# Rebalancing of softmax and layer-norm work across the Scalar, Vector and GpSimd streams of the pipelined attention step

A Trainium2 kernel in raw Bass, reviewed for correctness before it was run.

## The reference

~~~python
import numpy as np
import jax
import jax.numpy as jnp
def _softmax(x, axis=-1):
    return jax.nn.softmax(x, axis=axis)
def _gelu(x):
    return jax.nn.gelu(x, approximate=True)
def _silu(x):
    return jax.nn.silu(x)
def _sigmoid(x):
    return jax.nn.sigmoid(x)
def _layernorm(x, axis=-1, eps=1e-05):
    m = jnp.mean(x, axis=axis, keepdims=True)
    v = jnp.var(x, axis=axis, keepdims=True)
    return (x - m) / jnp.sqrt(v + eps)
def _scatter_add(tgt, idx, src, axis=0):
    return tgt.at[idx].add(src)
def _segment_sum(src, seg, n):
    return jax.ops.segment_sum(src, seg, n)
kernel_name = 'mk_vit_tower_cls_d1_tok_img256_r4_b2dc70'
def setup_inputs(seed: int=0):
    np.random.seed(seed)
    _w = jnp.asarray
    def _rec_inputs():
        import jax
        import jax.numpy as jnp
        _rk = jax.random.key(seed)
        x = -0.00016672 + 0.999947 * jax.random.normal(jax.random.fold_in(_rk, 1), (128, 3, 224, 224), jnp.float32)
        cls_tok = 0.02 * jax.random.normal(jax.random.fold_in(_rk, 5), (1, 1, 64), jnp.float32)
        return (x, cls_tok)
    x, cls_tok = _rec_inputs()
    def _L0_tok_setup():
        import jax, jax.numpy as jnp
        import numpy as np
        PATCH = 16
        key = jax.random.key(seed)
        k1, k2, k3 = jax.random.split(key, 3)
        B, C, H, Wd = (64, 3, 96, 96)
        E = 64
        pdim = PATCH * PATCH * C
        x = jax.random.normal(k1, (B, C, H, Wd), dtype=jnp.float32)
        W = jax.random.normal(k2, (E, pdim), dtype=jnp.float32) * pdim ** (-0.5)
        b = jax.random.normal(k3, (E,), dtype=jnp.float32) * 0.01
        return {'x': x, 'W': W, 'b': b}
    _L0_tok_all = _L0_tok_setup()
    _L0_tok_in = {k: v for k, v in _L0_tok_all.items() if k in ('W', 'b')}
    del _L0_tok_all
    def _L0_attn_setup():
        import jax, jax.numpy as jnp
        import numpy as np
        key = jax.random.key(seed)
        k1, k2, k3 = jax.random.split(key, 3)
        d = 64
        x = jax.random.normal(k1, (8, 512, d), dtype=jnp.float32)
        Wq = jax.random.normal(k2, (d, d), dtype=jnp.float32) * d ** (-0.5)
        Wk = jax.random.normal(k3, (d, d), dtype=jnp.float32) * d ** (-0.5)
        return {'x': x, 'Wq': Wq, 'Wk': Wk}
    _L0_attn_all = _L0_attn_setup()
    _L0_attn_in = {k: v for k, v in _L0_attn_all.items() if k in ('Wq', 'Wk')}
    del _L0_attn_all
    def _L0_ffn_setup():
        import jax, jax.numpy as jnp
        import numpy as np
        E = 8
        K = 2
        D = 64
        H = 128
        DOUT = 64
        EPS = 1e-05
        key = jax.random.key(seed)
        ks = jax.random.split(key, 9)
        s = 0.02
        return {'x': jax.random.normal(ks[0], (4, 2048, D), jnp.float32), 'gamma': 1.0 + 0.05 * jax.random.normal(ks[1], (D,), jnp.float32), 'beta': 0.05 * jax.random.normal(ks[2], (D,), jnp.float32), 'Wr': 0.01 * jax.random.normal(ks[3], (D, E), jnp.float32), 'br': jnp.zeros((E,), jnp.float32), 'W1': s * jax.random.normal(ks[4], (E, D, H), jnp.float32), 'b1': s * jax.random.normal(ks[5], (E, H), jnp.float32), 'W2': s * jax.random.normal(ks[6], (E, H, DOUT), jnp.float32), 'b2': s * jax.random.normal(ks[7], (E, DOUT), jnp.float32)}
    _L0_ffn_all = _L0_ffn_setup()
    _L0_ffn_in = {k: v for k, v in _L0_ffn_all.items() if k in ('gamma', 'beta', 'Wr', 'br', 'W1', 'b1', 'W2', 'b2')}
    del _L0_ffn_all
    return {'x': x, 'cls_tok': cls_tok, 'L0_tok_W': _L0_tok_in['W'], 'L0_tok_b': _L0_tok_in['b'], 'L0_attn_Wq': _L0_attn_in['Wq'], 'L0_attn_Wk': _L0_attn_in['Wk'], 'L0_ffn_gamma': _L0_ffn_in['gamma'], 'L0_ffn_beta': _L0_ffn_in['beta'], 'L0_ffn_Wr': _L0_ffn_in['Wr'], 'L0_ffn_br': _L0_ffn_in['br'], 'L0_ffn_W1': _L0_ffn_in['W1'], 'L0_ffn_b1': _L0_ffn_in['b1'], 'L0_ffn_W2': _L0_ffn_in['W2'], 'L0_ffn_b2': _L0_ffn_in['b2']}
def reference(x, cls_tok, L0_tok_W, L0_tok_b, L0_attn_Wq, L0_attn_Wk, L0_ffn_gamma, L0_ffn_beta, L0_ffn_Wr, L0_ffn_br, L0_ffn_W1, L0_ffn_b1, L0_ffn_W2, L0_ffn_b2):
    import jax
    import jax.numpy as jnp
    def _L0_tok_ref(x, W, b):
        import jax, jax.numpy as jnp
        import numpy as np
        PATCH = 16
        B, C, H, Wd = x.shape
        p = PATCH
        nH, nW = (H // p, Wd // p)
        patches = x.reshape(B, C, nH, p, nW, p)
        patches = patches.transpose(0, 2, 4, 1, 3, 5)
        patches = patches.reshape(B, nH * nW, C * p * p)
        return jnp.einsum('bnk,ek->bne', patches, W) + b
    def _L0_attn_ref(x, Wq, Wk):
        import jax, jax.numpy as jnp
        import numpy as np
        d = x.shape[-1]
        scale = d ** (-0.5)
        q = jnp.einsum('bnd,ed->bne', x, Wq)
        k = jnp.einsum('bnd,ed->bne', x, Wk)
        sim = jnp.einsum('bid,bjd->bij', q, k) * scale
        attn = jax.nn.softmax(sim, axis=-1)
        out = jnp.einsum('bij,bjd->bid', attn, x)
        return out
    def _L0_ffn_ref(x, gamma, beta, Wr, br, W1, b1, W2, b2):
        import jax, jax.numpy as jnp
        import numpy as np
        E = 8
        K = 2
        D = 64
        H = 128
        DOUT = 64
        EPS = 1e-05
        mu = jnp.mean(x, axis=-1, keepdims=True)
        var = jnp.mean(jnp.square(x - mu), axis=-1, keepdims=True)
        xn = (x - mu) * jax.lax.rsqrt(var + EPS) * gamma + beta
        logits = jnp.einsum('bsd,de->bse', xn, Wr) + br
        top_vals, top_idx = jax.lax.top_k(logits, K)
        w = jax.nn.softmax(top_vals, axis=-1)
        w_full = jnp.einsum('bsk,bske->bse', w, jax.nn.one_hot(top_idx, E, dtype=w.dtype))
        y = jnp.zeros(x.shape[:-1] + (DOUT,), x.dtype)
        for e in range(E):
            h = jax.nn.gelu(jnp.einsum('bsd,dh->bsh', xn, W1[e]) + b1[e], approximate=False)
            y_e = jnp.einsum('bsh,hd->bsd', h, W2[e]) + b2[e]
            y = y + y_e * w_full[..., e, None]
        return y
    h = _L0_tok_ref(x, L0_tok_W, L0_tok_b)
    h = jnp.concatenate([jnp.broadcast_to(cls_tok, (h.shape[0], 1, h.shape[2])), h], axis=1)
    h = h + _L0_attn_ref(_layernorm(h, axis=-1), L0_attn_Wq, L0_attn_Wk)
    h = h + _L0_ffn_ref(_layernorm(h, axis=-1), L0_ffn_gamma, L0_ffn_beta, L0_ffn_Wr, L0_ffn_br, L0_ffn_W1, L0_ffn_b1, L0_ffn_W2, L0_ffn_b2)
    return h
_drawn_inputs = setup_inputs
def setup_inputs(seed=0):
    import zlib
    import numpy as np
    out = dict(_drawn_inputs(seed))
    spreads = {'L0_ffn_br': (0.0, 0.365)}
    factors = {'cls_tok': 3.915,
     'L0_tok_b': 3.084,
     'L0_ffn_gamma': 8.0,
     'L0_ffn_beta': 8.0,
     'L0_ffn_Wr': 6.459,
     'L0_ffn_W1': 4.409,
     'L0_ffn_b1': 8.0,
     'L0_ffn_W2': 4.367,
     'L0_ffn_b2': 11.761}
    for name, (base, spread) in spreads.items():
        noise = np.random.default_rng([zlib.crc32(name.encode()), seed]).standard_normal(out[name].shape)
        drawn = base * np.exp(spread * noise) if base else spread * noise
        out[name] = jnp.asarray(drawn.astype(out[name].dtype))
    for name, factor in factors.items():
        out[name] = (out[name] * factor).astype(out[name].dtype)
    return out
~~~

## The kernel before

This version passed the check below.

Parts that the change does not touch are left out, as marked.

~~~python
import concourse.bass as bass
from concourse import mybir
from contextlib import ExitStack
def vit_block_program(nc, x, tok_w, columns, wq, wk, w1, b1, wr, br, w2, b2, mats, selectors, priority, out):
    f32 = mybir.dt.float32
    f32r = mybir.dt.float32r
    ALU = mybir.AluOpType
    ACT = mybir.ActivationFunctionType
    AX = mybir.AxisListType
    P = 128
    NQ = x.shape[0]
    KC = x.shape[2]
    PATCHES = x.shape[4] // 2
    N = PATCHES + 1
    T = 2 * N
    D = P // 2
    E = w1.shape[1]
    C = (N + 1) // 2
    START = (0, N - C)
    ROWS = (N - C, C)
    EPS = 1e-5
    CHUNKS = 4
    S = 4 * E
    BANK = 512
    ctx = ExitStack()
    with ctx:
        def sb(name, shape, dt=f32):
            return ctx.enter_context(nc.sbuf_tensor(name, shape, dt))
        def sem(name):
            return ctx.enter_context(nc.semaphore(name))
# ... lines 31 to 61 left out
        banks = [ctx.enter_context(nc.psum_tensor(f"bank{b}", [P, BANK], f32)) for b in range(8)]
# ... lines 63 to 74 left out
        xc2 = sb("xc2", [P, T])
        xn2 = sb("xn2", [P, T])
        stat1 = sb("stat1", [P, T])
        stat2 = sb("stat2", [P, T])
        sq1_hi, sq1_lo, sq2_hi, sq2_lo = (sb(name, [P, T], f32r) for name in ("sq1_hi", "sq1_lo", "sq2_hi", "sq2_lo"))
        xn = [sb(f"xn{p}", [P, T]) for p in range(2)]
# ... lines 81 to 87 left out
        WIDE = [C, CHUNKS, 2, E]
# ... lines 89 to 113 left out
        var1_done, var2_done = sem("var1_done"), sem("var2_done")
        log1_ready, log2_ready = sem("log1_ready"), sem("log2_ready")
        rstd1_ready, rstd2_ready = sem("rstd1_ready"), sem("rstd2_ready")
        xn_ready = sem("xn_ready")
        z_done, z_ready = sem("z_done"), sem("z_ready")
        xnT_done, xnT_ready = sem("xnT_done"), sem("xnT_ready")
        s_done = sem("s_done")
        nmax_ready = sem("nmax_ready")
        exp_done = sem("exp_done")
        rsum_ready = sem("rsum_ready")
        probs_ready = [sem("probs_ready0"), sem("probs_ready1")]
        pT_done = sem("pT_done")
        pT_ready = [sem("pT_ready0"), sem("pT_ready1")]
        pv_done = sem("pv_done")
        h1_ready = sem("h1_ready")
        xn2_ready = sem("xn2_ready")
        xn2_kept = sem("xn2_kept")
        logits_done = sem("logits_done")
        logits_ready = sem("logits_ready")
        router_vec = sem("router_vec")
        exp_gap_ready = sem("exp_gap_ready")
        router_pool = sem("router_pool")
        VEC = 15
        POOL = 3
        def stages(t):
            return [0 <= t + d < NQ for d in (2, 1, 0, -1, -2)]
        ALL = [True] * 5
        PEELED_END = NQ - 2
        EMBED = (range(0, 2), range(2, 3), range(3, 4), range(4, KC))
# ... lines 143 to 154 left out
        with ExitStack() as pixels:
            xt = [pixels.enter_context(nc.sbuf_tensor(f"xt{p}", [P, KC, 2, 2 * PATCHES], f32)) for p in range(2)]
# ... lines 157 to 176 left out
        TURN_WT = E // 2
# ... lines 178 to 187 left out
        with nc.Block() as block:
# ... lines 189 to 213 left out
            def _(pe):
                def set_up():
# ... lines 216 to 221 left out
                    for e in range(E):
                        last = nc.tensor.matmul(b1_bank[:, e:e + 1], w1_sb[0:D, e, :], beta[0:D, :], start=True, stop=True)
                    last.then_inc(setup_mm, 1)
                    pe.wait_ge(setup_vec, SETUP_ATTENTION)
                def embed(c):
                    for half in range(2):
                        last = nc.tensor.matmul(tok_bank[D * half:D * half + D, 0:2 * PATCHES], tok_w_sb[:, c, :],
                                                xt_now[:, c, half, :], start=(c == 0), stop=(c == KC - 1))
                    return last
                def step(t, p, has):
                    nonlocal xt_now
                    emb, ln1, att, ln2, choose = has
                    o = 1 - p
                    xt_now = xt[p]
                    def embedding(part):
# ... lines 237 to 244 left out
                        for c in EMBED[part]:
                            last = embed(c)
                        if part == 3:
                            last.then_inc(tok_done, 1)
                    def scores(k):
                        if k == 0:
                            pe.wait_ge(z_ready, t + 1)
                        wait(pe, exp_done, 4 * t + 2 * k)
                        for c in range(2):
                            s = k * N + START[c]
                            for half in range(2):
                                a, b = D * half, D * half + D
                                last = nc.tensor.matmul(s_bank[half][0:C, c * N:c * N + N], z[p][a:b, s:s + C],
                                                        xn[p][a:b, k * N:k * N + N], start=True, stop=True)
                                if c == 1:
                                    last.then_inc(s_done, 1)
                    def transpose_probs(q):
                        half = q % 2
                        pe.wait_ge(probs_ready[half], 2 * t + q // 2 + 1)
                        wait(pe, pT_ready[half], 2 * t + q // 2)
                        for ic in range(2):
                            for jc in range(2):
                                o0 = jc * N + START[ic]
                                last = nc.tensor.transpose(pT_bank[half][0:C, o0:o0 + C],
                                                           probs[half][:, ic, START[jc]:START[jc] + C],
                                                           identity[0:C, 0:C])
                        last.then_inc(pT_done, 1)
                    def weigh(k):
                        for half in range(2):
# ... lines 274 to 277 left out
                        for jc in range(2):
                            for half in range(2):
                                last = nc.tensor.matmul(pv_bank[D * half:D * half + D, k * N:k * N + N],
                                                        xnT[p][0:ROWS[jc], k, jc, D * half:D * half + D],
                                                        probsT[half][0:ROWS[jc], jc, :],
                                                        start=(jc == 0), stop=(jc == 1))
                        last.then_inc(pv_done, 1)
                    if att:
                        scores(0)
                    if ln1:
                        pe.wait_ge(h_lo_ready, t + 2)
                        wait(pe, logits_ready, t - 1)
# ... lines 290 to 292 left out
                    if emb:
                        embedding(0)
                    if ln2:
                        pe.wait_ge(sq2_lo_ready, t)
                        wait(pe, xnT_ready, last_quad(t + 1))
# ... lines 298 to 300 left out
                    if emb:
                        embedding(1)
                    if att and not ln1:
                        scores(1)
                    if att:
                        transpose_probs(0)
                    if ln1:
                        pe.wait_ge(sq1_lo_ready, t + 2)
                        wait(pe, log2_ready, t)
                        nc.tensor.matmul(var_bank[:, 0:T], mean_r[:, :], sq1_hi[:, :], start=True, stop=False)
                        nc.tensor.matmul(var_bank[:, 0:T], mean_r[:, :], sq1_lo[:, :], start=False, stop=True)\
                            .then_inc(var1_done, 1)
                    if att:
                        if ln1:
                            scores(1)
                        transpose_probs(1)
                    if emb:
                        embedding(2)
                    if ln1:
                        pe.wait_ge(xn_ready, t + 2)
                        nc.tensor.matmul(var_bank[:, 0:T], qk_block[:, :], xn[o][:, :], start=True, stop=True)\
# ... lines 322 to 326 left out
                    if att:
                        transpose_probs(2)
                        transpose_probs(3)
                    if ln1:
                        pe.wait_ge(z_ready, t + 2)
                        for k in range(2):
                            for jc in range(2):
                                s = k * N + START[jc]
                                c0 = (2 * k + jc) * P
                                last = nc.tensor.transpose(var_bank[0:C, c0:c0 + P], xn[o][:, s:s + C], identity)
                        last.then_inc(xnT_done, 1)
                    if ln2:
                        pe.wait_ge(xn2_ready, t)
                        wait(pe, xn_ready, last_quad(t + 2))
                        wait(pe, xc1_ready, last_quad(t + 2))
                        if not ln1:
                            wait(pe, logits_ready, t - 1)
                        for n in range(CHUNKS):
                            s = (n // 2) * N + START[n % 2]
                            last = nc.tensor.matmul(xc_bank[0:C, 2 * E * n:2 * E * n + 2 * E], xn2[:, s:s + C],
                                                    wr_block[:, :], start=True, stop=True)
                        last.then_inc(logits_done, 1)
                    if att:
                        weigh(1)
# ... lines 351 to 364 left out
                def spread_weights(u, p, e, has_next):
                    if e == 0:
                        pe.wait_ge(wT_ready, u + 1)
                    if e == TURN_WT + 1 and has_next:
                        pe.wait_ge(wT_ready, u + 2)
                    elif e == TURN_WT:
# ... lines 371 to 375 left out
                def second_layer(u, p, e):
                    pe.wait_ge(gelu_ready, 16 * u + 2 * e + 2)
                    wait(pe, weighted_ready, 8 * u + e - 1)
                    for half in range(2):
                        last = nc.tensor.matmul(y_bank[e % 2][D * half:D * half + D, 0:T], w2_sb[:, e, :],
                                                gelu[e % 4][half][:, :], start=True, stop=True)
                    last.then_inc(y_done, 1)
                def transpose_weights(u, p):
                    pe.wait_ge(w_lo_ready, u + 1)
                    wait(pe, wb_ready, 8 * (u - 1) + TURN_WT - 1)
                    bank = spread_bank[(1 - p + TURN_WT) % 2]
                    for n in range(CHUNKS):
                        s = (n // 2) * N + START[n % 2]
                        last = nc.tensor.transpose(bank[0:S, s:s + C], w_now[p][:, n, :, :, :].rearrange("p a h e -> p (a h e)"),
                                                   identity[0:C, 0:C])
                    last.then_inc(wT_done, 1)
                def quad(u, p, has_next, _):
                    for e in range(0, E, 2):
                        if e == TURN_WT and has_next:
                            transpose_weights(u + 1, 1 - p)
                        for d in range(2):
                            if e + 2 < E:
                                first_layer(u, p, e + 2 + d)
                            elif has_next:
                                first_layer(u + 1, 1 - p, d)
                            spread_weights(u, p, e + d, has_next)
                        for d in range(2):
                            second_layer(u, p, e + d)
                pe.wait_ge(logits_ready, NQ)
                pe.wait_ge(log2_ready, NQ)
                pe.wait_ge(exp_done, 4 * NQ)
                pe.wait_ge(h1_ready, NQ)
                pe.wait_ge(xc2_ready, NQ)
                pe.wait_ge(expert_weights_loaded, 16 * 4)
                transpose_weights(0, 0)
                first_layer(0, 0, 0)
                first_layer(0, 0, 1)
                quads(pe, quad)
            @block.scalar
            def _(act):
                act.preload_act_table_set("natural_log_exp_and_others")
                act.wait_ge(tok_w_loaded, 16 * 2)
                act.wait_ge(setup_vec, SETUP_COLUMNS)
                def step(t, p, has):
                    emb, ln1, att, ln2, choose = has
                    o = 1 - p
                    def exps(q):
                        half = q % 2
                        act.wait_ge(nmax_ready, 4 * t + q + 1)
                        wait(act, pT_done, 4 * t + q - 1)
                        for c in range(2):
                            last = nc.scalar.activation(probs[half][:, c, :], s_bank[half][0:C, c * N:c * N + N],
                                                        ACT.Exp, bias=nmax[:, q, c:c + 1],
                                                        accum_out=psums[:, q, c:c + 1])
                        last.then_inc(exp_done, 1)
                    def take_probsT(q):
                        act.wait_ge(pT_done, 4 * t + q + 1)
                        wait(act, pv_done, 2 * t + q // 2)
                        nc.scalar.copy(probsT[0][:, :, :], pT_bank[0][0:C, 0:T].rearrange("p (c n) -> p c n", c=2))\
                            .then_inc(pT_ready[0], 1)
                    if att:
                        exps(0)
                    if ln1:
                        act.wait_ge(xc1_done, t + 2)
                        wait(act, xn_ready, t + 1)
                        nc.scalar.activation(stat1[:, :], xc_bank[:, 0:T], ACT.Square)
                        nc.scalar.activation(sq1_hi[:, :], xc_bank[:, 0:T], ACT.Square).then_inc(sq1_ready, 1)
                    if att and not ln1:
                        exps(1)
                    if ln2:
                        act.wait_ge(var2_done, t)
                        nc.scalar.activation(stat2[:, :], var_bank[:, 0:T], ACT.Ln, bias=eps2[:, :], scale=1.0 + EPS)\
                            .then_inc(log2_ready, 1)
                    if att and ln1:
                        exps(1)
                    if ln2:
                        act.wait_ge(log2_ready, t)
                        nc.scalar.activation(stat2[:, :], stat2[:, :], ACT.Exp, scale=-0.5)\
                            .then_inc(rstd2_ready, 1)
                    if ln1:
                        act.wait_ge(var1_done, t + 2)
                        nc.scalar.activation(stat1[:, :], var_bank[:, 0:T], ACT.Ln, bias=eps1[:, :])\
                            .then_inc(log1_ready, 1)
                    if ln1:
                        wait(act, xc2_ready, t)
                        nc.scalar.copy(xc1[o][:, :], xc_bank[:, 0:T]).then_inc(xc1_ready, 1)
                    if ln1:
                        act.wait_ge(log1_ready, t + 2)
                        nc.scalar.activation(stat1[:, :], stat1[:, :], ACT.Exp, scale=-0.5)\
                            .then_inc(rstd1_ready, 1)
                    if att:
                        take_probsT(0)
                    if att:
                        exps(2)
                        exps(3)
                    if choose:
                        act.wait_ge(router_vec, VEC * (t - 2) + 12)
                        nc.scalar.activation(exp_gap[:, :, :], gap[:, :, :], ACT.Exp, scale=-1.0)\
                            .then_inc(exp_gap_ready, 1)
                    if att:
                        take_probsT(2)
                    if emb:
                        act.wait_ge(tok_done, t + 3)
                        wait(act, h_kept, t + 1)
                        nc.scalar.activation(h_hi[p][:, :].rearrange("p (k n) -> p k n", k=2)[:, :, 1:N],
                                             tok_bank[:, 0:2 * PATCHES].rearrange("p (k n) -> p k n", k=2),
                                             ACT.Identity, bias=tok_b).then_inc(h_hi_ready, 1)
                    if att:
                        act.wait_ge(xc2_ready, t + 1)
                        wait(act, xn2_ready, t)
                        nc.scalar.activation(stat2[:, :], xc2[:, :], ACT.Square)
                        nc.scalar.activation(sq2_hi[:, :], xc2[:, :], ACT.Square).then_inc(sq2_ready, 1)
                def split_hi(u, p):
                    act.wait_ge(xn2_kept, u + 1)
                    wait(act, z1_done, 16 * u - 16)
                    for half in range(2):
                        a, b = D * half, D * half + D
                        nc.scalar.copy(x2[p][half][a:b, :], xn2_store[a:b, u, :]).then_inc(x2_hi_ready, 1)
                def fetch_weights(u, p):
                    act.wait_ge(router_pool, POOL * u + POOL)
                    wait(act, wT_done, u - 1)
# ... lines 497 to 511 left out
                def quad(u, p, has_next, has_after_next):
                    for e in range(E):
                        if e == TURN_WT and has_next:
                            take_wT(u + 1, 1 - p)
                        if e + 2 < E:
# ... lines 517 to 533 left out
            def _(dve):
# ... lines 535 to 553 left out
                def set_up():
# ... lines 555 to 558 left out
                    for half in range(2):
                        a, b = D * half, D * half + D
                        done(nc.vector.tensor_scalar(qk_block[a:b, a:b], qk_bank[a:b, a:b], float(D) ** -0.5, None, ALU.mult))
                    assert count[0] == SETUP_ATTENTION
                    for half in range(2):
                        a, b = D * half, D * half + D
                        nc.vector.tensor_scalar(wr_block[a:b, half * E:half * E + E], wr_sb[a:b, :], gamma[a:b, :], None, ALU.mult)
                    nc.vector.tensor_tensor(br_full[0:C, :, :, :].rearrange("p c a e -> p (c a) e"),
                                            br_sb[0:C, :, :, :].rearrange("p c a e -> p (c a) e"),
                                            br_bank[0:C, 0:E].unsqueeze(1).to_broadcast([C, 2 * CHUNKS, E]), ALU.add)
                    dve.wait_ge(setup_mm, 2)
                    nc.vector.tensor_tensor(b1_full[:, :], b1_bank[:, 0:E], b1_sb[:, :], ALU.add)
                    done(nc.vector.tensor_scalar(w1_sb[:, :, :], w1_sb[:, :, :], gamma, None, ALU.mult))
                    done(nc.vector.tensor_copy(w1_hi[:, :, :], w1_sb[:, :, :]))
                    dve.wait_ge(expert_weights_loaded, 16 * 4)
# ... lines 574 to 576 left out
                def step(t, p, has):
                    emb, ln1, att, ln2, choose = has
                    o = 1 - p
                    def maxima(q):
                        half = q % 2
                        dve.wait_ge(s_done, 4 * t + q + 1)
                        nc.vector.tensor_reduce(nmax[:, q, :], s_bank[half][0:C, 0:T].rearrange("p (c n) -> p c n", c=2),
                                                axis=AX.X, op=ALU.max, negate=True).then_inc(nmax_ready, 1)
                    def reciprocals(q):
                        dve.wait_ge(exp_done, 4 * t + q + 1)
                        nc.vector.reciprocal(rsums[:, q, :], psums[:, q, :]).then_inc(rsum_ready, 1)
                    def normalize(q):
                        dve.wait_ge(rsum_ready, 4 * t + q + 1)
                        for c in range(2):
                            last = nc.vector.tensor_scalar(probs[q % 2][:, c, :], probs[q % 2][:, c, :],
                                                           rsums[:, q, c:c + 1], None, ALU.mult)
                        last.then_inc(probs_ready[q % 2], 1)
                    def take_probsT(q):
                        dve.wait_ge(pT_done, 4 * t + q + 1)
                        wait(dve, pv_done, 2 * t + q // 2)
                        nc.vector.tensor_copy(probsT[1][:, :, :],
                                              pT_bank[1][0:C, 0:T].rearrange("p (c n) -> p c n", c=2))\
                            .then_inc(pT_ready[1], 1)
                    def choice(u, first_step, end):
                        for r in range(first_step, end):
# ... lines 602 to 609 left out
                            elif r == 2:
                                step = nc.vector.tensor_tensor(ranked[:, :, :, :], is_max[:, :, :, :], prio[0:C, :, :, :], ALU.mult)
                            elif r == 3:
                                step = nc.vector.tensor_reduce(best[:, :, :], ranked[:, :, :, :], axis=AX.X, op=ALU.max)
# ... lines 614 to 616 left out
                            elif r == 5:
                                step = nc.vector.scalar_tensor_tensor(rest[:, :, :, :], first[:, :, :, :], -3.0e38,
                                                                      logits[:, :, :, :], ALU.mult, ALU.add)
                            elif r == 6:
                                step = nc.vector.tensor_reduce(top2[:, :, :], rest[:, :, :, :], axis=AX.X, op=ALU.max)
                            elif r == 7:
                                step = nc.vector.tensor_tensor(is_max[:, :, :, :], rest[:, :, :, :], wide(top2), ALU.is_equal)
                            elif r == 8:
                                step = nc.vector.tensor_tensor(ranked[:, :, :, :], is_max[:, :, :, :], prio[0:C, :, :, :], ALU.mult)
                            elif r == 9:
                                step = nc.vector.tensor_reduce(best[:, :, :], ranked[:, :, :, :], axis=AX.X, op=ALU.max)
                            elif r == 10:
                                step = nc.vector.tensor_tensor(second[:, :, :, :], ranked[:, :, :, :], wide(best), ALU.is_equal)
                            elif r == 11:
                                step = nc.vector.tensor_tensor(gap[:, :, :], top1[:, :, :], top2[:, :, :], ALU.subtract)
                            elif r == 12:
                                dve.wait_ge(exp_gap_ready, u + 1)
                                step = nc.vector.tensor_scalar(sum_exp[:, :, :], exp_gap[:, :, :], 1.0, None, ALU.add)
                            elif r == 13:
                                step = nc.vector.reciprocal(weight1[:, :, :], sum_exp[:, :, :])
                            elif r == 14:
                                step = nc.vector.tensor_tensor(weight2[:, :, :], exp_gap[:, :, :], weight1[:, :, :], ALU.mult)
                            step.then_inc(router_vec, 1)
                    if att:
                        maxima(0)
                        maxima(1)
                    if ln2:
                        dve.wait_ge(sq2_ready, t)
                        nc.vector.tensor_tensor(sq2_lo[:, :], stat2[:, :], sq2_hi[:, :].bitcast(f32), ALU.subtract)\
                            .then_inc(sq2_lo_ready, 1)
                    if choose:
                        choice(t - 2, 2, 3)
                    if att:
                        reciprocals(0)
                    if choose:
                        choice(t - 2, 3, 5)
                    if ln1:
                        dve.wait_ge(sq1_ready, t + 2)
                        nc.vector.tensor_tensor(sq1_lo[:, :], stat1[:, :], sq1_hi[:, :].bitcast(f32), ALU.subtract)\
                            .then_inc(sq1_lo_ready, 1)
                    if choose:
                        choice(t - 2, 5, 7)
                    if att:
                        reciprocals(1)
                    if ln2:
                        dve.wait_ge(h_kept, t)
                        nc.vector.tensor_tensor(h1_store[:, t - 1, :], pv_bank[:, 0:T], h1_store[:, t - 1, :], ALU.add)\
                            .then_inc(h1_ready, 1)
                    if choose:
                        choice(t - 2, 7, 8)
                    if att and not ln1:
                        maxima(2)
                    if ln2:
                        dve.wait_ge(rstd2_ready, t)
                        wait(dve, xn2_kept, t - 1)
                        wait(dve, logits_done, t - 1)
                        nc.vector.tensor_tensor(xn2[:, :], xc2[:, :], stat2[:, :], ALU.mult).then_inc(xn2_ready, 1)
                    if att and ln1:
                        maxima(2)
                    if ln1:
                        dve.wait_ge(rstd1_ready, t + 2)
                        nc.vector.tensor_tensor(xn[o][:, :], xc_bank[:, 0:T], stat1[:, :], ALU.mult)\
                            .then_inc(xn_ready, 1)
                    if att:
                        take_probsT(1)
                    if choose:
                        choice(t - 2, 8, 9)
                    if att:
                        maxima(3)
                    if choose:
                        choice(t - 2, 9, 10)
                    if att:
                        reciprocals(2)
                    if choose:
                        choice(t - 2, 10, 11)
                    if ln1:
                        dve.wait_ge(z_done, t + 2)
                        nc.vector.tensor_copy(z[o][:, :], var_bank[:, 0:T]).then_inc(z_ready, 1)
                    if choose:
                        choice(t - 2, 11, 12)
                    if att:
                        reciprocals(3)
                        normalize(3)
                    if choose:
                        choice(t - 2, 12, 15)
                    if att:
                        take_probsT(3)
                    if ln1:
                        dve.wait_ge(xnT_done, t + 2)
                        nc.vector.tensor_copy(xnT[o][:, :, :, :],
                                              var_bank[0:C, :].rearrange("p (k j d) -> p k j d", k=2, j=2))\
                            .then_inc(xnT_ready, 1)
                    if ln2:
                        dve.wait_ge(logits_done, t)
                        nc.vector.tensor_tensor(logits[:, :, :, :],
                                                xc_bank[0:C, 0:2 * E * CHUNKS].rearrange("p (c a e) -> p c a e", a=2, e=E),
                                                br_full[0:C, :, :, :], ALU.add).then_inc(logits_ready, 1)
                    if emb:
                        dve.wait_ge(h_hi_ready, t + 3)
                        wait(dve, h_kept, t + 1)
                        patches = lambda tile: tile.rearrange("p (k n) -> p k n", k=2)
                        nc.vector.scalar_tensor_tensor(patches(h_lo[p][:, :])[:, :, 1:N], patches(tok_bank[:, 0:2 * PATCHES]),
                                                       tok_b, patches(h_hi[p][:, :])[:, :, 1:N].bitcast(f32),
                                                       ALU.add, ALU.subtract).then_inc(h_lo_ready, 1)
                    if ln2:
                        choice(t - 1, 0, 1)
                    if att:
                        dve.wait_ge(pv_done, 2 * t + 2)
                        wait(dve, sq2_ready, t)
                        nc.vector.tensor_tensor(xc2[:, :], pv_bank[:, 0:T], xc1[p][:, :], ALU.add)\
                            .then_inc(xc2_ready, 1)
                    if ln2:
                        choice(t - 1, 1, 2)
                def weights_lo(u, p):
# ... lines 731 to 733 left out
                def weigh_expert(u, p, e):
# ... lines 735 to 737 left out
                    nc.vector.scalar_tensor_tensor(weighted[e % 2][:, :], y_bank[e % 2][:, 0:T], b2_sb[:, e:e + 1],
                                                   wb[e % 2][:, :], ALU.add, ALU.mult)\
                        .then_inc(weighted_ready, 1)
                def add_expert(u, p, e):
# ... lines 742 to 753 left out
                def quad(u, p, has_next, _):
                    for e in range(E):
                        if e == 2 and has_next:
                            weights_lo(u + 1, 1 - p)
                        weigh_expert(u, p, e)
                        if e > 0:
                            add_expert(u, p, e - 1)
                        elif not (isinstance(u, int) and u == 0):
                            add_expert(u - 1, 1 - p, E - 1)
                steps(dve, step, {-1: set_up, NQ + 1: lambda: weights_lo(0, 0)})
                quads(dve, quad)
                add_expert(NQ - 1, 1, E - 1)
            @block.gpsimd
            def _(pool):
                def wide(column):
                    return column[:, :, :].unsqueeze(3).to_broadcast(WIDE)
                def step(t, p, has):
                    emb, ln1, att, ln2, choose = has
                    def normalize(q):
                        half = q % 2
                        pool.wait_ge(rsum_ready, 4 * t + q + 1)
                        nc.gpsimd.tensor_tensor(probs[half][:, :, :], probs[half][:, :, :],
                                                rsums[:, q, :].unsqueeze(2).to_broadcast([C, 2, N]), ALU.mult)\
                            .then_inc(probs_ready[half], 1)
                    if ln1:
                        pool.wait_ge(h_hi_ready, t + 2)
                        pool.wait_ge(h_lo_ready, t + 2)
                        nc.gpsimd.tensor_tensor(h1_store[:, t + 1, :], h_hi[1 - p][:, :].bitcast(f32),
                                                h_lo[1 - p][:, :].bitcast(f32), ALU.add).then_inc(h_kept, 1)
                    if att:
                        normalize(0)
                        normalize(1)
                    if ln2:
                        pool.wait_ge(xn2_ready, t)
                        nc.gpsimd.tensor_copy(xn2_store[:, t - 1, :], xn2[:, :]).then_inc(xn2_kept, 1)
                    if att:
                        normalize(2)
                    if choose:
                        b = POOL * (t - 2)
                        pool.wait_ge(router_vec, VEC * (t - 2) + VEC)
                        nc.gpsimd.tensor_tensor(part_a[:, :, :, :], first[:, :, :, :], wide(weight1), ALU.mult)\
                            .then_inc(router_pool, 1)
                        nc.gpsimd.tensor_tensor(part_b[:, :, :, :], second[:, :, :, :], wide(weight2), ALU.mult)\
                            .then_inc(router_pool, 1)
                        pool.wait_ge(router_pool, b + 2)
                        nc.gpsimd.tensor_tensor(w_store[:, t - 2, :, :, :], part_a[:, :, :, :], part_b[:, :, :, :], ALU.add)\
                            .then_inc(router_pool, 1)
                def split_lo(u, p):
                    for half in range(2):
                        a, b = D * half, D * half + D
                        c, d = D * (1 - half), D * (1 - half) + D
                        pool.wait_ge(xn2_kept, u + 1)
                        pool.wait_ge(x2_hi_ready, 2 * u + half + 1)
                        wait(pool, x2_lo_ready, 2 * u + half)
                        nc.gpsimd.tensor_tensor(x2[p][half][c:d, :], xn2_store[a:b, u, :],
                                                x2[p][half][a:b, :].bitcast(f32), ALU.subtract)\
                            .then_inc(x2_lo_ready, 1)
                def quad(u, p, has_next, has_after_next):
                    if has_after_next:
                        split_lo(u + 2, p)
                def first_quads():
# ... lines 815 to 821 left out
SETUP_COLUMNS, SETUP_ATTENTION, SETUP_ALL = 9, 11, 14
def kernel(**inputs):
# ... lines 824 to 828 left out
    PATCH, PARTS = 16, 128
    B, CH, H, W = a["x"].shape
    nh, nw = H // PATCH, W // PATCH
    D = a["L0_tok_W"].shape[0]
    E = a["L0_ffn_W1"].shape[0]
    NQ = B // 4
    rows = PARTS // PATCH
    chunks = PATCH // rows
    x = a["x"].reshape(NQ, 2, 2, CH, nh, chunks, rows, nw, PATCH).transpose(0, 6, 8, 3, 5, 1, 2, 4, 7)
    x = np.ascontiguousarray(x).reshape(NQ, PARTS, CH * chunks, 2, 2 * nh * nw)
    twice = lambda m: np.concatenate([m, m], axis=0)
    arrays = {
        "x": x,
        "tok_w": a["L0_tok_W"].T.reshape(CH * chunks, PARTS, D).transpose(1, 0, 2),
        "columns": twice(np.stack([a["L0_tok_b"], a["cls_tok"].reshape(D), a["L0_ffn_gamma"], a["L0_ffn_beta"]], axis=1)),
        "wq": a["L0_attn_Wq"],
# ... lines 845 to 861 left out
    for name, value in arrays.items():
        feeds[name + "_in"] = np.ascontiguousarray(value, dtype=np.float32)
        handles[name] = nc.dram_tensor(name + "_in", value.shape, mybir.dt.float32, kind="ExternalInput").ap()
    N = nh * nw + 1
    out = nc.dram_tensor("tokens_out", (NQ, PARTS, 2 * N), mybir.dt.float32, kind="ExternalOutput").ap()
# ... lines 867 to 870 left out
~~~

## The change

The change shortens the critical path of one pipelined step. The first softmax normalization of each step moves from GpSimd to the Vector engine, directly behind its reciprocal. The second block of exponentials is split so that its first half fills the time the Scalar engine would spend waiting for the second layer norm's variance. The first layer norm's log, copy and exp now run ahead of the second layer norm's exp, and the `xn2` multiply moves behind the `z` copy, since its consumers come later.

~~~diff
--- before.py
+++ after.py
@@ -418,17 +418,19 @@
                 act.wait_ge(setup_vec, SETUP_COLUMNS)
                 def step(t, p, has):
                     emb, ln1, att, ln2, choose = has
                     o = 1 - p
-                    def exps(q):
+                    def exps(q, chunks=(0, 1)):
                         half = q % 2
-                        act.wait_ge(nmax_ready, 4 * t + q + 1)
-                        wait(act, pT_done, 4 * t + q - 1)
-                        for c in range(2):
+                        if chunks[0] == 0:
+                            act.wait_ge(nmax_ready, 4 * t + q + 1)
+                            wait(act, pT_done, 4 * t + q - 1)
+                        for c in chunks:
                             last = nc.scalar.activation(probs[half][:, c, :], s_bank[half][0:C, c * N:c * N + N],
                                                         ACT.Exp, bias=nmax[:, q, c:c + 1],
                                                         accum_out=psums[:, q, c:c + 1])
-                        last.then_inc(exp_done, 1)
+                        if c == 1:
+                            last.then_inc(exp_done, 1)
                     def take_probsT(q):
                         act.wait_ge(pT_done, 4 * t + q + 1)
                         wait(act, pv_done, 2 * t + q // 2)
                         nc.scalar.copy(probsT[0][:, :, :], pT_bank[0][0:C, 0:T].rearrange("p (c n) -> p c n", c=2))\
@@ -441,29 +443,31 @@
                         nc.scalar.activation(stat1[:, :], xc_bank[:, 0:T], ACT.Square)
                         nc.scalar.activation(sq1_hi[:, :], xc_bank[:, 0:T], ACT.Square).then_inc(sq1_ready, 1)
                     if att and not ln1:
                         exps(1)
+                    if att and ln1:
+                        exps(1, (0,))
                     if ln2:
                         act.wait_ge(var2_done, t)
                         nc.scalar.activation(stat2[:, :], var_bank[:, 0:T], ACT.Ln, bias=eps2[:, :], scale=1.0 + EPS)\
                             .then_inc(log2_ready, 1)
                     if att and ln1:
-                        exps(1)
+                        exps(1, (1,))
+                    if ln1:
+                        act.wait_ge(var1_done, t + 2)
+                        nc.scalar.activation(stat1[:, :], var_bank[:, 0:T], ACT.Ln, bias=eps1[:, :])\
+                            .then_inc(log1_ready, 1)
+                    if ln1:
+                        wait(act, xc2_ready, t)
+                        nc.scalar.copy(xc1[o][:, :], xc_bank[:, 0:T]).then_inc(xc1_ready, 1)
+                    if ln1:
+                        act.wait_ge(log1_ready, t + 2)
+                        nc.scalar.activation(stat1[:, :], stat1[:, :], ACT.Exp, scale=-0.5)\
+                            .then_inc(rstd1_ready, 1)
                     if ln2:
                         act.wait_ge(log2_ready, t)
                         nc.scalar.activation(stat2[:, :], stat2[:, :], ACT.Exp, scale=-0.5)\
                             .then_inc(rstd2_ready, 1)
-                    if ln1:
-                        act.wait_ge(var1_done, t + 2)
-                        nc.scalar.activation(stat1[:, :], var_bank[:, 0:T], ACT.Ln, bias=eps1[:, :])\
-                            .then_inc(log1_ready, 1)
-                    if ln1:
-                        wait(act, xc2_ready, t)
-                        nc.scalar.copy(xc1[o][:, :], xc_bank[:, 0:T]).then_inc(xc1_ready, 1)
-                    if ln1:
-                        act.wait_ge(log1_ready, t + 2)
-                        nc.scalar.activation(stat1[:, :], stat1[:, :], ACT.Exp, scale=-0.5)\
-                            .then_inc(rstd1_ready, 1)
                     if att:
                         take_probsT(0)
                     if att:
                         exps(2)
@@ -647,8 +651,9 @@
                     if choose:
                         choice(t - 2, 2, 3)
                     if att:
                         reciprocals(0)
+                        normalize(0)
                     if choose:
                         choice(t - 2, 3, 5)
                     if ln1:
                         dve.wait_ge(sq1_ready, t + 2)
@@ -665,34 +670,34 @@
                     if choose:
                         choice(t - 2, 7, 8)
                     if att and not ln1:
                         maxima(2)
+                    if att and ln1:
+                        maxima(2)
+                    if ln1:
+                        dve.wait_ge(rstd1_ready, t + 2)
+                        nc.vector.tensor_tensor(xn[o][:, :], xc_bank[:, 0:T], stat1[:, :], ALU.mult)\
+                            .then_inc(xn_ready, 1)
+                    if att:
+                        take_probsT(1)
+                    if choose:
+                        choice(t - 2, 8, 9)
+                    if att:
+                        maxima(3)
+                    if choose:
+                        choice(t - 2, 9, 10)
+                    if att:
+                        reciprocals(2)
+                    if choose:
+                        choice(t - 2, 10, 11)
+                    if ln1:
+                        dve.wait_ge(z_done, t + 2)
+                        nc.vector.tensor_copy(z[o][:, :], var_bank[:, 0:T]).then_inc(z_ready, 1)
                     if ln2:
                         dve.wait_ge(rstd2_ready, t)
                         wait(dve, xn2_kept, t - 1)
                         wait(dve, logits_done, t - 1)
                         nc.vector.tensor_tensor(xn2[:, :], xc2[:, :], stat2[:, :], ALU.mult).then_inc(xn2_ready, 1)
-                    if att and ln1:
-                        maxima(2)
-                    if ln1:
-                        dve.wait_ge(rstd1_ready, t + 2)
-                        nc.vector.tensor_tensor(xn[o][:, :], xc_bank[:, 0:T], stat1[:, :], ALU.mult)\
-                            .then_inc(xn_ready, 1)
-                    if att:
-                        take_probsT(1)
-                    if choose:
-                        choice(t - 2, 8, 9)
-                    if att:
-                        maxima(3)
-                    if choose:
-                        choice(t - 2, 9, 10)
-                    if att:
-                        reciprocals(2)
-                    if choose:
-                        choice(t - 2, 10, 11)
-                    if ln1:
-                        dve.wait_ge(z_done, t + 2)
-                        nc.vector.tensor_copy(z[o][:, :], var_bank[:, 0:T]).then_inc(z_ready, 1)
                     if choose:
                         choice(t - 2, 11, 12)
                     if att:
                         reciprocals(3)
@@ -780,9 +785,8 @@
                         pool.wait_ge(h_lo_ready, t + 2)
                         nc.gpsimd.tensor_tensor(h1_store[:, t + 1, :], h_hi[1 - p][:, :].bitcast(f32),
                                                 h_lo[1 - p][:, :].bitcast(f32), ALU.add).then_inc(h_kept, 1)
                     if att:
-                        normalize(0)
                         normalize(1)
                     if ln2:
                         pool.wait_ge(xn2_ready, t)
                         nc.gpsimd.tensor_copy(xn2_store[:, t - 1, :], xn2[:, :]).then_inc(xn2_kept, 1)
~~~

## The check

The check is the build for the chip, then a run in the instruction-level simulator with its race detector on. The run must end, and the outputs must be finite and agree with the reference within bounds. The ways it can end:

A. it passes
B. a data race: two accesses to the same memory (SBUF, PSUM or DRAM) that nothing orders, a PSUM bank conflict among them
C. a semaphore race: a wait that different increments can meet, or an increment or clear that is not ordered with a wait and can change what the wait sees
D. deadlock or hang: instructions wait on each other for ever, whether the build finds the cycle, the simulator stops, or the run times out
E. NaN or inf turns up in an output or on the way
F. wrong values: finite, but they differ from the reference by more than the check allows
G. a read of memory that was never written or still holds another tile's data, or an access out of bounds
H. the build refuses the kernel: no space, an operand or instruction that the hardware rules do not allow, or a check of the builder such as low-precision accumulation
I. the chip stops the program with an error

## The review, before the run

Sizes: NQ = 32, N = 197, T = 394, C = 99. The flags cover a fill (t = -2, -1, 0, 1), a full body, and a drain (t = 30 to 33). Each was traced.

**`probs_ready[0]`, two incrementing engines (least trusted).** The Vector engine now gives count 2t+1 (`normalize(0)`) and GpSimd gives 2t+2 (`normalize(2)`).
- Within a step, GpSimd waits `rsum_ready >= 4t+3`. That comes from `reciprocals(2)`, which follows `normalize(0)` on the Vector engine.
- Across steps, the next `normalize(0)` follows `exp_done >= 4(t+1)+1`. That exp waited `pT_done >= 4t+3`, and the transpose behind it waited `probs_ready[0] >= 2t+2`.
- So the increments are totally ordered and each wait has one possible source. `probs_ready[1]` already mixed GpSimd (q=1) and Vector (q=3) in this way.

**`probs[0]`, `rsums`, `psums`.** `normalize(0)` reads the exps after `reciprocals(0)` waited `exp_done >= 4t+1`. It reads `rsums` after `dve.wait_ge(rsum_ready, 4 * t + q + 1)`, so the same-engine read-after-write has its semaphore. The next writer, `exps(2)`, waits `pT_done >= 4t+1`. The two-chunk form with one increment on the last chunk is the one `normalize(3)` already used.

**Split `exps(1)`.** Chunk 0 keeps both waits: `nmax_ready >= 4t+2` and `pT_done >= 4t`. Chunk 1 follows on the same queue. Only `c == 1` increments, so `exp_done` still rises by four per step. `scores(1)` waits `exp_done >= 4t+2`, so `s_bank[1]` is not rewritten before both chunks are read. `maxima(1)` has finished with that bank because of `nmax_ready`. Each chunk has its own `psums` column. At t = 31 the unsplit call is used, and the two conditions exclude each other.

**Scalar reorder and PSUM.**
- `var_bank`: the `stat2` Ln still signals `log2_ready` before PE writes var1. The `stat1` Ln precedes `rstd1_ready`, then `xn_ready`, then the z matmul.
- `xc_bank`: the copy to `xc1` stays ahead of the `stat1` Exp, so `xn`, which waits `rstd1_ready`, cannot read the bank alongside it.
- `stat2`: Exp waits `log2_ready`, `xn2` waits `rstd2_ready`, and the next Square waits `xn2_ready >= t`.

**Moved `xn2`.** It keeps its waits on `rstd2_ready`, `xn2_kept` and `logits_done`. It still precedes the Vector write of `xc2` in the same step. PE logits and the GpSimd copy both wait `xn2_ready >= t`.

**Deadlock.** GpSimd now reaches `normalize(2)` only after `xn2`, which stands behind the Vector wait `z_done >= t+2`.
- PE issues the z matmul before `transpose_probs(2)`. It needs `xn` and `transpose_probs(1)`, and the latter needs `normalize(1)`, which precedes the `xn2_store` copy on GpSimd.
- The Vector work before `xn2` needs `exps(2)`, which waits for `maxima(2)` and transpose 0, and `scores(1)`, which waits for `exps(1)`. Nothing there needs `normalize(2)`.
- The Scalar wait for `var1_done` needs `transpose_probs(0)`, hence `normalize(0)`. On the Vector engine that depends on `scores(0)`, `exps(0)` and the previous step's `sq2_ready`.
- var1 also needs `sq1_lo`, whose squares come before that wait, and `log2_ready`, which the Scalar engine has already issued.
- With `exps(1)` complete before the var1 wait, `reciprocals(1)` and `maxima(2)` proceed.
- At t = 31, without `ln1`, `xn2` waits for `reciprocals(2)`. Its exp follows `take_probsT(0)` and transpose 0, so that chain is also acyclic.

**`pv_bank`.** `take_probsT(1)` remains behind the `h1_store` add on the Vector engine, so the order seen by `weigh(0)` is unchanged.

**Other.** `normalize(0)` is an fp32 SBUF `tensor_scalar` starting at partition 0 with a `[C,1]` scalar, already legal for q=3. Products are the same fp32 multiplies, so router ties do not move. No buffer or shape is added. The waits in the omitted lines cannot be read, but the visible order they could rely on is kept.

Chances: A 0.91, B 0.03, C 0.02, D 0.02, E 0.003, F 0.007, G 0.003, H 0.005, I 0.002.

Forecast: A.

## The result

The version passed the check.

## An earlier try

An earlier version of this change failed with a data race:

~~~text
PsumBankConflict: PSUM bank conflict (core 0): DVE READ(bank1) and the earlier Activation READ(bank1) both use PSUM bank 1, partitions 0-31, and nothing orders them: the earlier instruction is Activation instruction #6 and engine DVE is only synchronized with Activation instructions through #5. Two engines may not access one 2048-byte PSUM bank within the same 32-partition quadrant at the same time, reads included and whether or not their bytes overlap (here partitions 0-127 on Activation and 0-127 on DVE): the bank is one single-ported RAM per partition and the hardware does not arbitrate. On trn2 the NEFF runs to completion and NRT reports TRAINIUM_NC_ERROR_TYPE_PSUM_COLLISION (NRT_EXEC_COMPLETED_WITH_ERR, code 1004), a colliding read can return corrupted data and a colliding Activation or DVE write is mostly dropped; measured for every pairing of a PE write, an Activation read or write and a DVE read or write in one block, clean across quadrants and across banks. Order the two with a semaphore wait, or put them on different banks. (neuron-cc's scheduler fences such pairs, in a pass concourse does not run; Tile serializes the accesses to each PSUM bank.)
[cut]
~~~

From that version to this one:

~~~diff
--- before.py
+++ after.py
@@ -450,34 +450,33 @@
                         act.wait_ge(var2_done, t)
                         nc.scalar.activation(stat2[:, :], var_bank[:, 0:T], ACT.Ln, bias=eps2[:, :], scale=1.0 + EPS)\
                             .then_inc(log2_ready, 1)
                     if att and ln1:
                         exps(1, (1,))
                     if ln1:
                         act.wait_ge(var1_done, t + 2)
                         nc.scalar.activation(stat1[:, :], var_bank[:, 0:T], ACT.Ln, bias=eps1[:, :])\
                             .then_inc(log1_ready, 1)
+                    if ln1:
+                        wait(act, xc2_ready, t)
+                        nc.scalar.copy(xc1[o][:, :], xc_bank[:, 0:T]).then_inc(xc1_ready, 1)
+                    if ln1:
+                        act.wait_ge(log1_ready, t + 2)
+                        nc.scalar.activation(stat1[:, :], stat1[:, :], ACT.Exp, scale=-0.5)\
+                            .then_inc(rstd1_ready, 1)
                     if ln2:
                         act.wait_ge(log2_ready, t)
                         nc.scalar.activation(stat2[:, :], stat2[:, :], ACT.Exp, scale=-0.5)\
                             .then_inc(rstd2_ready, 1)
-                    if ln1:
-                        act.wait_ge(log1_ready, t + 2)
-                        nc.scalar.activation(stat1[:, :], stat1[:, :], ACT.Exp, scale=-0.5)\
-                            .then_inc(rstd1_ready, 1)
                     if att:
                         take_probsT(0)
                     if att:
                         exps(2)
-                    if ln1:
-                        wait(act, xc2_ready, t)
-                        nc.scalar.copy(xc1[o][:, :], xc_bank[:, 0:T]).then_inc(xc1_ready, 1)
-                    if att:
                         exps(3)
                     if choose:
                         act.wait_ge(router_vec, VEC * (t - 2) + 12)
                         nc.scalar.activation(exp_gap[:, :, :], gap[:, :, :], ACT.Exp, scale=-1.0)\
                             .then_inc(exp_gap_ready, 1)
                     if att:
                         take_probsT(2)
                     if emb:
                         act.wait_ge(tok_done, t + 3)
~~~

## Which parts matter

Each of these was run through the same check:

- the change without its part at lines 669 to 673 (from `if ln2:`) of the kernel before: failed with a data race ("RaceCondition: Single-core race (core 0) / WRITE(xn2) without proper synchronization with prior op READ(xn2) which is Pool instruction #12, but this WRITE is only synchronized with Pool instructions through #11. / Prior Instruction I-4048 :  PL TensorCopy wait:S[xn2_ready]>=1 out=[dt.float32@xn2_store_set:[[12608, 128], [1, 394]]] in=[dt.float32@xn2_set:[[394, 128], [1, 394]]]  update:S[xn2_kept]++1")
- the change without its part at lines 695 to 784 (from `if choose:`) of the kernel before: failed with a data race ("RaceCondition: Single-core race (core 0) / READ(probs0) without proper synchronization with prior op WRITE(probs0) which is DVE instruction #31, but this READ is only synchronized with DVE instructions through #30. / Prior Instruction I-2798 : DVE TensorScalarPtr wait:S[rsum_ready]>=1 out=[dt.float32@probs0_set:[[394, 99], [1, 197]]] in=[dt.float32@probs0_set:[[394, 99], [1, 197]], dt.float32@rsums_set:[[8, 99], [1, 1]]] op0=AluOpType.mult reverse0=False op1=AluOpType.bypass reverse1=False apply_transpose=False is_tensor_scalar_addr=False is_scalar_tenso")

## Why

**The copy out of `xc_bank`.** This is the place the earlier try decides. The Scalar engine reads the bank with `nc.scalar.copy(xc1[o][:, :], xc_bank[:, 0:T])`. The Vector engine reads it in the `xn` multiply, which waits `rstd1_ready, t + 2`, and the `stat1` Exp gives that count.

In the passing version the copy precedes that Exp in the Scalar stream, so the wait covers the copy. In the earlier try the copy stood behind the Exp and behind `exps(2)`, so the wait covered everything up to the Exp and not the copy. The report fits this: Vector was synchronized "only" through #5 while the Scalar reader was #6. It names bank 1, and the printed code does not show which bank `xc_bank` is.

Counting fits. At t = -2 the Scalar engine runs the `h_hi` activation. At t = -1 it runs two Squares, Ln, Exp (5) and the copy (6), if numbering starts at one and set-up adds nothing. Both accesses were reads, and reads collide too.

**The `xn2` move.** The multiply waits `wait(dve, xn2_kept, t - 1)`, which protects against the previous trip's copy on GpSimd. That is enough for one write per trip.

The run without the part at lines 669 to 673 raced with the copy that waits `xn2_ready>=1`, which is the copy of t = 1. The write at t = 2 waits `xn2_kept >= 1` and would be ordered, so the racing write belongs to t = 1. The reading that fits is that the old multiply stayed beside the new one.

**`normalize(0)` on Vector.** It waits `rsum_ready >= 4t+1`, rewrites `probs[0]` in place and increments `probs_ready[0]`. GpSimd's `normalize(2)` waits for `4t+3`, given by `reciprocals(2)` later in the Vector stream, so counts 2t+1 and 2t+2 have one order. The next trip's `normalize(0)` follows `exps(0)`, which waits `pT_done >= 4t+3`, behind the transpose that waited for 2t+2.

The run without lines 695 to 784 leaves GpSimd's `normalize(0)` in place. The printed Vector instruction waits `rsum_ready>=1`, so it is `normalize(0)` of t = 0. The report stops at the Vector instruction just before it, which fits a GpSimd reader ordered only by the reciprocal. That part also holds the new place of `xn2`, but t = 0 has no `ln2`, so the omission could not yet matter.

**The split of `exps(1)`.** Chunk 0 carries both waits. Chunk 1 follows on the same queue, and only `c == 1` increments, so `exp_done` still rises by four per trip. Incrementing on both chunks would let `scores(1)` pass `exp_done >= 4t+2` early (not run).

**Deadlock.** GpSimd's order is `normalize(1)`, the `xn2` copy, `normalize(2)`. On Vector, `xn2` now stands behind the wait for `z_done`. On PE the z matmul precedes `transpose_probs(2)`, so it does not stand behind that trip's wait for `normalize(2)`.

Pushing `xn2` behind Vector's `take_probsT(3)` would close a cycle (not run). That wait needs PE's `transpose_probs(3)`, which follows `transpose_probs(2)`, which waits for `normalize(2)`. On GpSimd `normalize(2)` comes after the wait for `xn2_ready`.

**Not settled.** The sources of the partial versions are not printed, so what each contained is inferred. No run isolates the `exps` split or the later place of `rstd2`. The orderings in the left-out lines rest on the pass alone, and no timing is shown.

## On a chip

The pass says nothing about speed. By the Trainium skill's page on SBUF, a Vector `tensor_scalar` that enters a 2-port mode and issues first locks GpSimd out for the whole instruction, so the moved `normalize(0)` could cost some of what it saves. No chip run is shown.

## The review in hindsight

The forecast was right, and two of its steps stand out. One is "The copy to `xc1` stays ahead of the `stat1` Exp, so `xn`, which waits `rstd1_ready`, cannot read the bank alongside it." The earlier try broke exactly that order and failed with a bank conflict. The other is the deadlock trace that placed the z matmul ahead of `transpose_probs(2)` on PE, which shows that the new place of `xn2` behind `z_done` does not put it behind `normalize(2)` on PE.

The review gave its least trust to `probs_ready[0]` and closed it by a chain of counts across steps. The leave-out run shows a race on `probs[0]` itself, which fits both engines keeping the normalization. The review's lines on `probs[0]` cover that buffer correctly when one engine does each normalization. No step in the review is contradicted by a run.

## What to carry to other kernels

When instructions are reordered on one engine, list what each completion increment covered by standing behind other instructions, and check that nothing a waiting engine relied on has left that set. A PSUM read that slips behind the increment another engine waits on can become a bank conflict with that engine's access to the same bank and quadrant, even if that access is a read. When work moves to another engine or place, confirm that the old copy is gone: waits counted for one write per trip may not protect a second one.
